# A change to a kernel

A Trainium2 kernel in raw Bass. Each change is traced through the code before it is run; then its result is given, and at the end why.

## The inputs

From the reference program:

~~~python
kernel_name = 'mk_vit_tower_d1_tok_img1024_r4_2910c6'
~~~

The reference program's inputs, by name, type and shape:

~~~text
x: float32 [32, 512, 256, 4]
L0_tok_weight: float32 [256, 4]
L0_tok_weighted_sum: float32 [256, 256]
L0_attn_Wq: float32 [256, 256]
L0_attn_bq: float32 [256]
L0_attn_Wk: float32 [256, 256]
L0_attn_bk: float32 [256]
L0_attn_Wv: float32 [256, 256]
L0_attn_bv: float32 [256]
L0_attn_Wo: float32 [256, 256]
L0_attn_bo: float32 [256]
L0_attn_Wpk: float32 [256, 256]
L0_attn_bpk: float32 [256]
L0_attn_Wpq: float32 [256, 256]
L0_attn_bpq: float32 [256]
L0_attn_rel_emb: float32 [128, 256]
L0_attn_ln_g: float32 [256]
L0_attn_ln_b: float32 [256]
L0_ffn_router_w: float32 [256, 8]
L0_ffn_router_b: float32 [8]
L0_ffn_w1: float32 [8, 256, 1024]
L0_ffn_b1: float32 [8, 1024]
L0_ffn_w2: float32 [8, 1024, 256]
L0_ffn_b2: float32 [8, 256]
~~~

## The kernel

This version passes the check below. Parts that the changes do not touch are left out, as marked.

~~~python
from contextlib import ExitStack
import numpy as np
import concourse.bass as bass
from concourse import mybir
F32 = mybir.dt.float32
BF16 = mybir.dt.bfloat16
I32 = mybir.dt.int32
U32 = mybir.dt.uint32
ALU = mybir.AluOpType
ACT = mybir.ActivationFunctionType
AX = mybir.AxisListType
P = 128
S = 512
H = 256
# ... lines 15 to 18 left out
HC = H // P
# ... lines 20 to 22 left out
NE = 8
TOPK = 512
FC = DFF // P
CT = TOPK // P
# ... lines 27 to 29 left out
TW = 2 * TLOW
# ... lines 31 to 34 left out
SIDE_A = (0, 0, 0, 1, 1, 2)
SIDE_B = (0, 1, 2, 0, 1, 0)
RUNS = ((0, 3), (3, 5), (5, 6))
ST = SLOTS * HD
PLAIN = 3
TERMS = 6
ROWS = ST + TERMS + PLAIN
# ... lines 42 to 47 left out
HIGHS = 8
# ... lines 49 to 56 left out
BITS = 30
OCT = P // NH
def after(eng, sem, count):
    if not isinstance(count, int) or count > 0:
        eng.wait_ge(sem, count)
def settled(eng, sem, count, passed):
    after(eng, sem, count)
    if not isinstance(count, int):
        eng.sem_inc(passed, 1)
def peeled(eng, steps, body, each=1):
    rounds = steps // each
    assert rounds * each == steps
    for e in range(each):
        body(e, e == steps - 1)
    if rounds > 2:
        with eng.Fori(1, rounds - 1, 1) as i:
            for e in range(each):
                body(each * i + e, False)
    if rounds > 1:
        for at in range(steps - each, steps):
            body(at, at == steps - 1)
def build(nc, io, B):
    T = B * S
    NT = T // P
    with ExitStack() as top:
        def sem(name):
            return top.enter_context(nc.semaphore(name))
        def dram(name, shape, dt=F32):
            return nc.dram_tensor(name, shape, dt).ap()
        passed = sem("passed")
# ... lines 87 to 97 left out
        with ExitStack() as ctx:
            project(nc, io, B, ctx, sem, passed, d_tab, d_plain, d_stack, d_kterm, d_v, d_h)
        with ExitStack() as ctx:
            attend(nc, io, B, ctx, sem, passed, d_tab, d_plain, d_stack, d_kterm, d_v, d_skew, d_ctx)
        with ExitStack() as ctx:
            scores = ctx.enter_context(nc.sbuf_tensor("scores", [P, NE, NT], F32))
            with ExitStack() as inner:
                output(nc, io, B, inner, sem, passed, scores, d_h, d_ctx, d_xg)
            chosen = ctx.enter_context(nc.sbuf_tensor("chosen", [P, NE, CT], U32))
            w1, w2, b2 = (ctx.enter_context(nc.sbuf_tensor(name, shape, F32)) for name, shape in (
                ("w1", [P, 2, HC, DFF]), ("w2", [P, 2, FC, H]), ("b2", [P, 2, H])))
            w_in = [sem(f"e_w_in{u}") for u in range(2)]
# ... lines 110 to 113 left out
            with ExitStack() as inner:
                choose(nc, io, NT, inner, sem, passed, scores, chosen, d_scores, d_floor, load_expert)
            with ExitStack() as inner:
                experts(nc, io, T, inner, sem, passed, chosen, d_xg, w1, w2, b2, w_in, load_expert)
def project(nc, io, B, ctx, sem, passed, d_tab, d_plain, d_stack, d_kterm, d_v, d_h):
    def sb(name, shape, dt=F32):
        return ctx.enter_context(nc.sbuf_tensor("p_" + name, shape, dt))
    def ps(name, shape):
        return ctx.enter_context(nc.psum_tensor("p_ps_" + name, shape, F32))
# ... lines 123 to 132 left out
    x_in = [sem(f"p_x_in{u}") for u in range(2)]
    with ExitStack() as tctx:
        def tsb(name, shape, dt=F32):
            return tctx.enter_context(nc.sbuf_tensor("t_" + name, shape, dt))
        def tps(name, shape):
            return tctx.enter_context(nc.psum_tensor("t_ps_" + name, shape, F32))
# ... lines 139 to 144 left out
        pick = tsb("pick", [P, 2, TW])
# ... lines 146 to 160 left out
        t_low = tps("low", [2 * NH, 2 * TW])
        t_in, t_const, t_dve, t_pe, t_pool, t_out = (
            sem("t_" + n) for n in ("in", "const", "dve", "pe", "pool", "out"))
# ... lines 164 to 179 left out
        with nc.Block() as block:
            @block.sync
            def _(sp):
                for dst, src in loads:
                    sp.dma_start(dst[:], src).then_inc(t_in, 16)
                for u in range(2):
                    sp.dma_start(xt[:, u], xT[u].rearrange("d (c p) s -> p (d c) s", p=P)).then_inc(x_in[u], 16)
                sp.wait_ge(t_dve, 26)
                for w in range(2):
                    for c in range(HC):
                        sp.dma_start(d_tab[w, :, c * P:(c + 1) * P, :].rearrange("t p x -> p t x"),
                                     parts[:, w, c]).then_inc(t_out, 16)
                sp.dma_start(d_plain.rearrange("t h x -> h t x"), plain_parts[:]).then_inc(t_out, 16)
                sp.wait_ge(t_out, 16 * (2 * HC + 1))
            @block.gpsimd
            def _(pool):
                nc.gpsimd.memset(minus_half[:], -0.5).then_inc(t_const, 1)
                pool.wait_ge(t_const, 1)
                pool.wait_ge(t_dve, 3)
                nc.gpsimd.tensor_tensor(rstd[:, 1:2], rstd[:, 0:1], minus_half[:, 0:1],
                                        ALU.pow).then_inc(t_pool, 1)
            @block.vector
            def _(dve):
                done = [0]
                def step(ins, wait=True):
                    done[0] += 1
                    ins.then_inc(t_dve, 1)
                    if wait:
                        dve.wait_ge(t_dve, done[0])
# ... lines 209 to 235 left out
                for c in range(HC):
                    for side in range(2):
                        ins = nc.vector.tensor_scalar(
# ... lines 239 to 241 left out
                for c in range(HC):
                    ins = nc.vector.tensor_scalar(own_low[:, c], own[:, c], consts[:, 0, c, 0:1], None, ALU.mult)
# ... lines 244 to 254 left out
            def _(pe):
# ... lines 256 to 266 left out
                for w in range(2):
                    for c in range(HC):
                        of = pos[:, w, c * P:(c + 1) * P]
# ... lines 270 to 298 left out
    (h_done, h_kept, st_done, mo_done, ve_done, rs_done, xn_done, turn_done, turnA, turnD,
     qk_done, qk_kept, t_done, t_kept, low_done, mid_done, parts_done, v_done, v_kept,
     v_const) = (sem("p_" + n) for n in (
# ... lines 302 to 304 left out
    h_out = [sem(f"p_h_out{u}") for u in range(2)]
    v_out, t_out = sem("p_v_out"), sem("p_t_out")
    parts_out = [sem(f"p_parts_out{u}") for u in range(2)]
    DMAS = 2 * len(RUNS) * HC
    CH = 2 * HC
    pairs = B // 2
    with nc.Block() as block:
        @block.sync
        def _(sp):
            def body(i, last):
                for u in range(2):
# ... lines 316 to 326 left out
                    for c in range(HC):
                        to = d_stack[n, c * NH // HC:(c + 1) * NH // HC].rearrange("h d j x -> (h d) j x")
                        for j0, j1 in RUNS:
                            of = part_q[:, u, SIDE_A[j0], c].unsqueeze(1).to_broadcast([P, j1 - j0, S])
                            sp.dma_start(to[:, j0:j1, 0:S], of).then_inc(parts_out[u], 16)
# ... lines 332 to 342 left out
        def _(pe):
# ... lines 344 to 353 left out
            def turn(n):
# ... lines 355 to 357 left out
                for c in range(HC):
                    for t in range(QT):
                        mm = pe.transpose(m_turn[:, c, t * P:(t + 1) * P], xn[:, t, c * P:(c + 1) * P], ident[:])
                    mm.then_inc(turn_done, 1)
# ... lines 362 to 400 left out
            def body(i, last):
                batch(2 * i, i, 0, True)
                batch(2 * i + 1, i, 1, not last)
            peeled(pe, pairs, body)
        @block.scalar
        def _(act):
            def keep_h(n, i, u, half):
# ... lines 408 to 411 left out
                nc.scalar.activation(h_sb[:, u, 2 * half:2 * half + 2], m_h[:, 2 * half:2 * half + 2],
                                     ACT.Identity).then_inc(h_kept, 1)
            def keep_turned(n):
                after(act, turn_done, HC * n + 1)
                nc.scalar.activation(xnT[:, 0], m_turn[:, 0], ACT.Identity).then_inc(turnA, 1)
            def keep_qk(n, i, u, m):
# ... lines 418 to 425 left out
                if m < HC:
                    nc.scalar.activation(full_q[:, c], src, ACT.Identity, bias=qk_bias[:, 0, c:c + 1])
                    ins = nc.scalar.activation(part_q[:, u, 0, c], src, ACT.Identity,
                                               bias=qk_bias[:, 0, c:c + 1])
                else:
                    for out in (full_k[:, c], part_k[:, u, 0, c]):
                        ins = nc.scalar.activation(out, src, ACT.Identity, bias=qk_bias[:, 2, c:c + 1])
                ins.then_inc(qk_kept, 1)
            def keep_terms(n):
# ... lines 435 to 438 left out
                nc.scalar.activation(part_t[:, 0], m_t[:], ACT.Identity, bias=kterm_bias[:]).then_inc(t_kept, 1)
# ... lines 440 to 452 left out
            def body(i, last):
                batch(2 * i, i, 0, True)
                batch(2 * i + 1, i, 1, not last)
            peeled(act, pairs, body)
        @block.gpsimd
        def _(pool):
# ... lines 459 to 477 left out
            def body(i, last):
                batch(2 * i, 0, True)
                batch(2 * i + 1, 1, not last)
            peeled(pool, pairs, body)
        @block.vector
        def _(dve):
# ... lines 484 to 493 left out
            def norm(n, u):
                after(dve, rs_done, n + 1)
                after(dve, turn_done, HC * n)
                for t in range(QT):
                    ins = nc.vector.tensor_scalar(xn[:, t], h_sb[:, u, t], moments[:, t, 0:1], rstd[:, t:t + 1],
                                                  ALU.subtract, ALU.mult)
                ins.then_inc(xn_done, 1)
            def keep_turned(n):
                after(dve, turn_done, HC * n + 2)
                nc.vector.tensor_copy(xnT[:, 1], m_turn[:, 1]).then_inc(turnD, 1)
            def keep_v(n, half):
# ... lines 505 to 507 left out
                nc.vector.tensor_tensor(
# ... lines 509 to 511 left out
                    ALU.add).then_inc(v_kept, 1)
            def split(n, u, m):
                c = m % HC
                after(dve, low_done, (CH + 1) * n + m + 1)
                if m < HC:
                    a, mid, low = rest_q[:, c], part_q[:, u, 1, c], part_q[:, u, 2, c]
                elif m < CH:
                    a, mid, low = rest_k[:, c], part_k[:, u, 1, c], part_k[:, u, 2, c]
                else:
                    a, mid, low = full_t[:], part_t[:, 1], part_t[:, 2]
                nc.vector.tensor_copy(mid, a).then_inc(mid_done, 1)
                after(dve, mid_done, (CH + 1) * n + m + 1)
                nc.vector.tensor_tensor(low, a, mid, ALU.subtract).then_inc(parts_done, 1)
# ... lines 525 to 545 left out
            def body(i, last):
                batch(2 * i, 0, True)
                batch(2 * i + 1, 1, not last)
            peeled(dve, pairs, body)
def attend(nc, io, B, ctx, sem, passed, d_tab, d_plain, d_stack, d_kterm, d_v, d_skew, d_ctx):
    def sb(name, shape, dt=F32):
        return ctx.enter_context(nc.sbuf_tensor("a_" + name, shape, dt))
    def ps(name, shape, dt=F32):
        return ctx.enter_context(nc.psum_tensor("a_ps_" + name, shape, dt))
# ... lines 555 to 562 left out
    high = sb("high", [P, HIGHS, 2, QT - 1])
# ... lines 564 to 573 left out
    const_in, past_in, zeroed, zeroed_p, past_kept = (
        sem("a_" + n) for n in ("const_in", "past_in", "zeroed", "zeroed_p", "past_kept"))
    stack_in = [sem(f"a_stack_in{u}") for u in range(SR)]
    values_in = [sem(f"a_values_in{u}") for u in range(2)]
    skew_out = [sem(f"a_skew_out{u}") for u in range(2)]
    bias_in = [sem(f"a_bias_in{u}") for u in range(AHEAD)]
    (tab_done, tab_kept, high_kept, parted, filled, s_done, s_kept, lowered, turn_done, turned,
     pv_done, ctx_kept, ctx_out) = (sem("a_" + n) for n in (
# ... lines 582 to 599 left out
    with nc.Block() as block:
        @block.sync
        def _(sp):
# ... lines 603 to 652 left out
            def body(b, last):
                for hh in range(NH):
                    n = NH * b + hh
                    if not (last and hh + NEXT >= NH):
                        m = hh + NEXT
                        read_tables(n + NEXT, b + m // NH, m % NH)
                    if hh % SH == 0:
                        g = hh // SH + SR - 1
                        if not (last and g >= NS):
                            settled(sp, s_done, QT * n, passed)
                            load_stack(b + g // NS, g % NS)
                    if not (last and hh + LEAD >= NH):
                        write_tables(n + LEAD, (hh + LEAD) % NH, hh + LEAD)
                    if hh == TURN + GH and not early(b, hh, NH):
                        settled(sp, pv_done, n - hh, passed)
                        load_values(b, 1)
                    if hh == NH // 2 + TURN + GH and not last:
                        settled(sp, pv_done, n - TURN - GH, passed)
                        load_values(b + 1, 0)
                    if hh % GH == (KEPT + 1) % GH and not early(b, hh, KEPT):
                        store_ctx(b, (hh - KEPT) // GH)
# ... lines 674 to 678 left out
        def _(pool):
# ... lines 680 to 690 left out
            def part(n, b, hh):
# ... lines 692 to 694 left out
                for at, t in ((FAR, 2), (FAR + 1, 3)):
                    ins = nc.gpsimd.tensor_copy(bias[:, r + at:r + at + t - 1],
                                                high[:, v, 0, t - 1:t].unsqueeze(2).to_broadcast([P, t - 1, P]))
                ins.then_inc(parted, 1)
                for out, of, right, count in (
# ... lines 700 to 704 left out
                    nc.gpsimd.affine_select(
                        blocks(r + out[0], (out[1], count)), blocks(r + of, (2, count)),
                        pattern=[[0, count], [-sign, P]], base=0, channel_multiplier=sign,
                        compare_op=ALU.is_gt if right else ALU.is_ge, fill=none).then_inc(parted, 1)
# ... lines 709 to 713 left out
            def body(b, last):
                for hh in range(NH):
                    n = NH * b + hh
                    if not (last and hh + LEAD >= NH):
                        keep_high(n + LEAD, hh + LEAD)
                    if not (last and hh + NEXT >= NH):
                        part(n + NEXT, b + (hh + NEXT) // NH, (hh + NEXT) % NH)
            peeled(pool, B, body, EACH)
        @block.tensor
        def _(pe):
            def tables(n, b, hh, part):
# ... lines 725 to 728 left out
                for k in range(2):
                    at = (S if w else 0) + (2 * half + k) * P
                    rows = ROWS if w else ST
# ... lines 732 to 752 left out
            def turn(n, hh, k):
# ... lines 754 to 759 left out
                mm.then_inc(turn_done, 1)
# ... lines 761 to 776 left out
            def body(b, last):
                for hh in range(NH):
                    n, m = NH * b + hh, hh + LEAD
                    for t in range(QT):
                        scores(n, hh, t)
                        if t == 0 and not early(b, hh, TURN + GH):
                            k, at = (hh - TURN) % GH, hh - TURN - (hh - TURN) % GH - GH
                            context(n - TURN - k - GH, b - 1 if at < 0 else b, at % NH // GH, k)
                        if not early(b, hh, TURN):
                            turn(n - TURN, (hh - TURN) % NH, t)
                        if t < 2 and not (last and m >= NH):
                            for part in (2 * t, 2 * t + 1):
                                tables(n + LEAD, b + m // NH, m % NH, part)
# ... lines 790 to 797 left out
        def _(act):
# ... lines 799 to 811 left out
            def keep_context(b, g):
                after(act, pv_done, GH * (NG * b + g + 1))
                after(act, ctx_out, 16 * (NG * b + g))
                nc.scalar.activation(ctx_sb[:, g % 2], m_ctx[:], ACT.Identity).then_inc(ctx_kept, 1)
# ... lines 816 to 818 left out
            def body(b, last):
                for hh in range(NH):
                    n, m = NH * b + hh, hh + LEAD
                    for t in range(QT):
                        if t == 2 and hh % GH == KEPT % GH and not early(b, hh, KEPT):
                            keep_context(b, (hh - KEPT) // GH)
                        if not early(b, hh, TURN):
                            exponent(n - TURN, (hh - TURN) % NH, t)
                        if t < 2 and not (last and m >= NH):
                            for part in (2 * t, 2 * t + 1):
                                keep_tables(n + LEAD, m, part)
# ... lines 830 to 836 left out
        def _(dve):
# ... lines 838 to 845 left out
            def fill(n, hh):
# ... lines 847 to 849 left out
                for w, (at, step) in enumerate(((LEFT[0], LEFT[1] - LEFT[0]), (RAW[1] + 1, 2))):
                    nc.vector.copy_predicated(
                        blocks(r + at, (step, QT - 1)), m_past[:, w].unsqueeze(1).to_broadcast([P, QT - 1, P]),
                        high[:, v, w].unsqueeze(2).to_broadcast([P, QT - 1, P])).then_inc(filled, 1)
# ... lines 854 to 871 left out
            def body(b, last):
                for hh in range(NH):
                    n = NH * b + hh
                    for t in range(QT):
                        add_bias(n, hh, t)
                        if t:
                            lower(n, hh, t - 1)
                        if t == 1 and not (last and hh == NH - 1):
                            fill(n + 1, (hh + 1) % NH)
                    lower(n, hh, QT - 1)
# ... lines 882 to 885 left out
def output(nc, io, B, ctx, sem, passed, scores, d_h, d_ctx, d_xg):
    def sb(name, shape, dt=F32):
        return ctx.enter_context(nc.sbuf_tensor("o_" + name, shape, dt))
    def ps(name, shape):
        return ctx.enter_context(nc.psum_tensor("o_ps_" + name, shape, F32))
    BUFS = 4
# ... lines 892 to 898 left out
    c_in, ctxn = sb("c_in", [P, BUFS, HC, S]), sb("ctxn", [P, 2, HC, S])
# ... lines 900 to 906 left out
    half_set, heads_in, heads_kept, wo_in, const_in = (
        sem("o_" + n) for n in ("half_set", "heads_in", "heads_kept", "wo_in", "const_in"))
    sums_in = [sem(f"o_sums_in{o}") for o in range(B // OCT)]
    c_loaded, h_loaded, h_stored, xg_stored = ([sem(f"o_{n}{u}") for u in range(BUFS)]
                                               for n in ("c_loaded", "h_loaded", "h_stored", "xg_stored"))
    (inverted, cut, share_done, scaled, o_done, h_added, h_done, st_done, mo_done, ve_done, rs_done, centred,
     xn_done, turn_done, turned, r_done, soft, exp_done, xg_done) = (sem("o_" + n) for n in (
# ... lines 914 to 919 left out
    with nc.Block() as block:
        @block.sync
        def _(sp):
# ... lines 923 to 973 left out
        def _(pool):
# ... lines 975 to 977 left out
            def add_bias(n):
                u = n % BUFS
                pool.wait_ge(h_loaded[u], 16 * (n // BUFS + 1))
                nc.gpsimd.tensor_tensor(h_in[:, u], h_in[:, u], bo_row[:].unsqueeze(1).to_broadcast([P, QT, H]),
                                        ALU.add).then_inc(h_added, 1)
# ... lines 983 to 997 left out
        def _(pe):
# ... lines 999 to 1013 left out
            def turn(n, u):
                after(pe, xn_done, n + 1)
                after(pe, turned, HC * n)
                for c in range(HC):
# ... lines 1018 to 1020 left out
                    mm.then_inc(turn_done, 1)
# ... lines 1022 to 1048 left out
        def _(act):
            def norm(n):
# ... lines 1051 to 1053 left out
                for t in range(QT):
                    ins = nc.scalar.activation(xg[:, u, t, 0:H], h_new[:, u, t], ACT.Identity,
                                               bias=minus_mean[:, v, t:t + 1])
                ins.then_inc(centred, 1)
                after(act, centred, n + 1)
                for t in range(QT):
                    ins = nc.scalar.activation(xg[:, u, t, 0:H], xg[:, u, t, 0:H], ACT.Identity,
                                               scale=rstd[:, v, t:t + 1])
                ins.then_inc(xn_done, 1)
            act.wait_ge(heads_in, 16)
            nc.scalar.activation(heads[:], heads_f[:], ACT.Identity).then_inc(heads_kept, 1)
            norm(0)
            norm(1)
            for n in range(B):
                for c in range(HC):
                    act.wait_ge(turn_done, HC * n + c + 1)
                    after(act, r_done, n)
                    nc.scalar.activation(xT[:, c], m_turn[:, c], ACT.Identity).then_inc(turned, 1)
# ... lines 1072 to 1076 left out
        def _(dve):
# ... lines 1078 to 1094 left out
            def scale(n, c):
# ... lines 1096 to 1101 left out
            def moments_of(n):
# ... lines 1103 to 1106 left out
                nc.vector.tensor_tensor(h_new[:, u], m_o[:, v], h_in[:, u], ALU.add).then_inc(h_done, 1)
# ... lines 1108 to 1117 left out
            def soft_scores(n, u):
                def step(ins, k):
                    ins.then_inc(soft, 1)
                    after(dve, soft, SOFT * n + k)
# ... lines 1122 to 1128 left out
                step(nc.vector.tensor_reduce(total[:], expd[:], AX.X, ALU.add), 4)
                step(nc.vector.reciprocal(share[:], total[:]), 5)
                nc.vector.tensor_tensor(xg[:, u, :, H:], expd[:], share[:].unsqueeze(2).to_broadcast([P, QT, NE]),
                                        ALU.mult).then_inc(xg_done, 1)
                step(nc.vector.tensor_tensor(scores[:, :, QT * n:QT * (n + 1)].rearrange("p e t -> p t e"), expd[:],
                                             share[:].unsqueeze(2).to_broadcast([P, QT, NE]), ALU.mult), 6)
            invert(0)
            cut_up(0)
            for n in range(3):
                for c in range(HC):
                    scale(n, c)
# ... lines 1140 to 1144 left out
            for n in range(B):
                if n + 3 < B:
                    scale(n + 3, 0)
                if n + 2 < B:
                    moments_of(n + 2)
                if n + 3 < B:
                    scale(n + 3, 1)
                soft_scores(n, n % BUFS)
                o = n // OCT + 1
                if n % OCT == 1 and o < octets:
                    invert(o)
                if n % OCT == 3 and o < octets:
                    cut_up(o)
def choose(nc, io, NT, ctx, sem, passed, scores, chosen, d_scores, d_floor, load_expert):
    def sb(name, shape, dt=F32):
        return ctx.enter_context(nc.sbuf_tensor("c_" + name, shape, dt))
    def ps(name, shape):
        return ctx.enter_context(nc.psum_tensor("c_ps_" + name, shape, F32))
    ET = NE * NT
    before = sb("before", [P, P], BF16)
    ones = sb("ones", [P, P], BF16)
    before_f, place = sb("before_f", [P, P]), sb("place", [P, 2, NT])
    group = sb("group", [P, P])
    CH = P // NE
    spread = sb("spread", [P, P // CH, NT])
# ... lines 1170 to 1176 stand in the diff
    mask = sb("mask", [P, NE, NT], BF16)
    above, equal = sb("above", [P, NE, NT]), sb("equal", [P, NE, NT])
    run, rank, sel = sb("run", [P, NE, NT]), sb("rank", [P, NE, NT]), sb("sel", [P, NE, NT])
    LOW = 32
    HIGH = TOPK // LOW
    iota, iotas = sb("iota", [P, P]), sb("iotas", [P, LOW, NT], BF16)
# ... lines 1183 to 1201 stand in the diff
            sp.dma_start(d_scores, scores[:]).then_inc(scores_out, 16)
            for dst, src in ((before_f, io["before"]), (iota, io["iota"]), (place, io["place"]),
                             (group, io["group"])):
                sp.dma_start(dst[:], src).then_inc(c_in, 16)
            sp.wait_ge(scores_out, 16)
            for e in range(NE):
                sp.dma_start(spread[e * CH:(e + 1) * CH],
# ... lines 1209 to 1225 stand in the diff
                pe.wait_ge(c_dve, ready)
                flat = mask[:].rearrange("p e t -> p (e t)")
                for g in range(ET // GB):
# ... lines 1229 to 1240 stand in the diff
            def step(ins):
                count[0] += 1
# ... lines 1243 to 1250 stand in the diff
            nc.vector.tensor_copy(iotas[:], iota[:, 0:LOW].unsqueeze(2).to_broadcast([P, LOW, NT]))
            nc.vector.tensor_copy(tile_of[:], place[:, 0])
# ... lines 1253 to 1270 stand in the diff
            step(nc.vector.tensor_scalar(pair[:, 1:2], m_count[:], -1.0, float(TOPK), ALU.mult, ALU.add))
            dve.wait_ge(floors_in, 16)
            by_expert = floors[:].rearrange("p (e c) k -> p e c k", c=CH)[:, :, 0]
            floor, room = (by_expert[:, :, k:k + 1].to_broadcast([P, NE, NT]) for k in range(2))
            step(nc.vector.tensor_tensor(above[:], scores[:], floor, ALU.is_gt))
            nc.vector.tensor_tensor(equal[:], scores[:], floor, ALU.is_equal)
            step(nc.vector.tensor_tensor(mask[:], scores[:], floor, ALU.is_equal))
            def ranks():
                below = m_below[:].rearrange("p g x -> p (g x)")
                every = m_all[:].rearrange("p g x -> p (g x)")
                flat = lambda x: x[:].rearrange("p e t -> p (e t)")
                step(nc.vector.tensor_copy(flat(run), every))
                step(nc.vector.tensor_tensor_scan(flat(rank), flat(restart), flat(run), 0.0, ALU.mult, ALU.add))
                step(nc.vector.tensor_tensor(flat(rank), flat(rank), flat(run), ALU.subtract))
                step(nc.vector.tensor_tensor(flat(rank), flat(rank), below, ALU.add))
            dve.wait_ge(c_pe, BITS + 2)
            ranks()
            step(nc.vector.tensor_tensor(sel[:], rank[:], room, ALU.is_lt))
            step(nc.vector.tensor_tensor(sel[:], sel[:], equal[:], ALU.mult))
            step(nc.vector.tensor_tensor(mask[:], sel[:], above[:], ALU.add))
            dve.wait_ge(c_pe, BITS + 3)
            ranks()
            step(nc.vector.tensor_tensor(sel[:], sel[:], above[:], ALU.add))
            step(nc.vector.scalar_tensor_tensor(rank[:], rank[:], 1.0, sel[:], ALU.add, ALU.mult))
            step(nc.vector.tensor_scalar_add(rank_i[:], rank[:], -1.0))
            nc.vector.tensor_scalar(digit[:, 0], rank_i[:], LOW - 1, None, ALU.bitwise_and)
            step(nc.vector.tensor_scalar(digit[:, 1], rank_i[:], LOW.bit_length() - 1, None,
# ... lines 1298 to 1322 stand in the diff
        return ctx.enter_context(nc.sbuf_tensor("e_" + name, shape, dt))
    def ps(name, shape):
# ... lines 1325 to 1339 stand in the diff
    with nc.Block() as block:
        @block.sync
        def _(sp):
            sp.dma_start(ident[:], io["ident"]).then_inc(const_in, 16)
            sp.dma_start(b1[:], io["b1T"]).then_inc(const_in, 16)
            def body(i, last):
                for u in range(2):
                    if not last:
                        settled(sp, ready, CT * (2 * i + u + 1), passed)
                        load_expert(sp, 2 * i + u + 2, u)
# ... lines 1350 to 1377 stand in the diff
            def turn(e, i, u):
                after(pe, rows_in[u], 16 * CT * (i + 1))
                after(pe, turnA, e)
                after(pe, turnD, e)
                for c in range(HC):
                    for t in range(CT):
                        mm = pe.transpose(m_turn[:, c, t * P:(t + 1) * P], rows[:, u, t, c * P:(c + 1) * P],
                                          ident[:])
                    mm.then_inc(turn_done, 1)
            turn(0, 0, 0)
            def body(i, last):
                for u in range(2):
                    e = 2 * i + u
                    after(pe, w_in[u], 16 * W * (i + 1))
                    after(pe, turnA, e + 1)
                    after(pe, turnD, e + 1)
                    for f in range(FC):
                        after(pe, one_kept, FC * e + f - 1)
                        for c in range(HC):
                            mm = pe.matmul(m_1[:, f % 2], w1[:, u, c, f * P:(f + 1) * P], rowsT[:, c],
                                           start=(c == 0), stop=(c == HC - 1))
                        mm.then_inc(one_done, 1)
                    if not (last and u == 1):
                        turn(e + 1, i + u, 1 - u)
                    after(pe, one_kept, FC * (e + 1))
                    for t in range(CT):
                        after(pe, two_kept, CT * e + t - 1)
                        for f in range(FC):
                            mm = pe.matmul(m_2[:, t % 2, 0:H], hidden[:, f, t * P:(t + 1) * P], w2[:, u, f],
                                           start=(f == 0), stop=(f == FC - 1))
                        mm.then_inc(two_done, 1)
            peeled(pe, NE // 2, body)
        @block.scalar
        def _(act):
            act.wait_ge(const_in, 32)
            def keep_turned(e):
                after(act, turn_done, HC * e + 1)
                nc.scalar.activation(rowsT[:, 0], m_turn[:, 0], ACT.Identity).then_inc(turnA, 1)
            keep_turned(0)
            def body(i, last):
                for u in range(2):
                    e = 2 * i + u
                    after(act, two_done, CT * e)
                    for f in range(FC):
                        after(act, one_done, FC * e + f + 1)
                        nc.scalar.activation(hidden[:, f], m_1[:, f % 2], ACT.Relu,
                                             bias=b1[:, e, f:f + 1]).then_inc(one_kept, 1)
                    if not (last and u == 1):
                        keep_turned(e + 1)
            body(0, False)
            for i in range(1, NE // 2):
# ... lines 1429 to 1449 stand in the diff
                                                ).then_inc(two_kept, 1)
# ... lines 1451 to 1457 stand in the diff
                body(i, i == NE // 2 - 1)
            dve.wait_ge(added, 16 * CT * NE)
def distances():
    d = np.arange(1 - S, S)
    mid, reach = SPAN // 2, NP
    a = np.abs(d).astype(np.float64)
    far = np.ceil(np.log(np.maximum(a, 1) / mid) / np.log((reach - 1) / mid) * (mid - 1) - 1e-6) + mid
    bucket = np.where(a <= mid, d, far * np.sign(d)).astype(np.int64)
    return np.clip(bucket + SPAN, 0, NP - 1)
def shape_constants(B):
    row = distances()
    low, high = row[0], row[-1]
    assert (row[:S - TLOW] == low).all() and (row[S - 2 + TLOW:] == high).all()
    pick = np.zeros((P, 2, TW), np.float32)
    for x in range(TW):
        d = x - TLOW
        for w, of in ((0, -d), (1, d)):
            pick[row[of + S - 1], w, x] += 1
            pick[low, w, x] -= 1
    ends = np.zeros((P, 2), np.float32)
    ends[low, 0] = ends[high, 1] = 1
# ... lines 1479 to 1482 left out
    place = np.stack([np.broadcast_to(np.arange(B * QT, dtype=np.float32), (P, B * QT)),
# ... lines 1484 to 1488 left out
    return {"heads": heads, "pick": pick, "ends": ends, "own": own, "ident": np.eye(P, dtype=np.float32),
            "past": np.stack([p[None, :] < p[:, None], p[None, :] >= p[:, None]], 1).astype(np.int32),
            "group": (p[:, None] * NE // P == p[None, :] * NE // P).astype(np.float32),
            "before": (p[:, None] < p[None, :]).astype(np.float32),
            "iota": np.ascontiguousarray(np.broadcast_to(p.astype(np.float32), (P, P))),
            "place": np.ascontiguousarray(place)}
def kernel(**inputs):
# ... lines 1496 to 1498 left out
    B = g["x"].shape[0]
# ... lines 1500 to 1514 left out
    result = run_bass_kernel_spmd(nc, [{"in_" + k: a for k, a in arrays.items()}], core_ids=[0])
    return result.results[0]["out"]
~~~

## The check

Each version is built for the chip and then run in the instruction-level simulator with its race detector on. The run must end, and the outputs must be finite and agree with the reference within bounds. A version can fail by a data race, a semaphore race, a deadlock, NaN or inf, wrong values, a read of memory that it has not written, or a refusal by the build. The simulator fills memory that was never written with NaN and refuses most reads of bytes that still belong to an earlier tile.

## Change 1, to the kernel above

~~~diff
--- before.py
+++ after.py
@@ -1170,7 +1170,8 @@
     marks = sb("marks", [P, P // CH, NT])
     pair = sb("pair", [P, 2])
     least = pair[:, 0:1].bitcast(I32)
-    trial, bit, enough = sb("trial", [P, 1], I32), sb("bit", [P, 1], I32), sb("enough", [P, 1], I32)
+    trial, either = sb("trial", [P, BITS], I32), sb("either", [P, BITS], I32)
+    bits, enough = sb("bits", [P, BITS], I32), sb("enough", [P, BITS], I32)
     held = sb("held", [P, 1])
     floors = sb("floors", [P, P, 2])
     restart = sb("restart", [P, NE, NT])
@@ -1183,19 +1184,22 @@
     rank_i, digit = sb("rank_i", [P, NE, NT], I32), sb("digit", [P, 2, NE, NT], I32)
     low, high = sb("low", [P, NE, NT], BF16), sb("high", [P, NE, NT], BF16)
     tile_of = sb("tile_of", [P, NT], BF16)
-    hot_low = sb("hot_low", [P, 2, LOW, NT], BF16)
-    hot_high = sb("hot_high", [P, 2, HIGH, NT], BF16)
-    what = sb("what", [P, 2, 2, HIGH, NT], BF16)
-    index = sb("index", [LOW, NE, HIGH])
+    hot_low = sb("hot_low", [P, 2, 2, LOW, NT], BF16)
+    hot_high = sb("hot_high", [P, 2, 2, HIGH, NT], BF16)
+    what = sb("what", [P, 2, 2, 2, HIGH, NT], BF16)
+    index = sb("index", [2 * LOW, NE // 2, HIGH])
     m_count = ps("m_count", [P, 1])
     GB = min(ET, S)
     m_below, m_all = ps("m_below", [P, ET // GB, GB]), ps("m_all", [P, ET // GB, GB])
-    m_list = ps("m_list", [LOW, NE, 2, HIGH])
-    (c_in, c_dve, c_pe, c_hot, c_listed, scores_out, spread_in, floor_out, floors_in) = (
-        sem("c_" + n) for n in ("in", "dve", "pe", "hot", "listed", "scores_out", "spread_in", "floor_out",
+    m_list = ps("m_list", [2 * LOW, NE // 2, 2, 2, HIGH])
+    (c_in, c_dve, c_pe, c_hot, c_what, c_listed, scores_out, spread_in, floor_out, floors_in) = (
+        sem("c_" + n) for n in ("in", "dve", "pe", "hot", "what", "listed", "scores_out", "spread_in", "floor_out",
                                 "floors_in"))
-    ROUND = 5
-    START = 4
+    START = 5
+    FIRST, ROUND, LAST = 5, 6, 4
+    END = START + FIRST + ROUND * (BITS - 2) + LAST
+    def round_start(r):
+        return START + (FIRST + ROUND * (r - 1) if r else 0)
     with nc.Block() as block:
         @block.sync
         def _(sp):
@@ -1209,17 +1213,17 @@
                              d_scores.rearrange("(c r) e t -> e c r t", c=CH)[e]).then_inc(spread_in, 16)
             for e in range(2):
                 load_expert(sp, e, e)
-            sp.wait_ge(c_dve, START + ROUND * BITS + 2)
+            sp.wait_ge(c_dve, END + 2)
             sp.dma_start(d_floor, pair[:]).then_inc(floor_out, 16)
             sp.wait_ge(floor_out, 16)
             sp.dma_start(floors[:], d_floor.partition_broadcast(P)).then_inc(floors_in, 16)
         @block.tensor
         def _(pe):
             pe.wait_ge(c_dve, START)
-            with pe.Fori(0, BITS, 1) as r:
-                after(pe, c_dve, START + ROUND * r + 2)
+            for r in range(BITS):
+                pe.wait_ge(c_dve, round_start(r) + 1)
                 pe.matmul(m_count[:], group[:], held[:], start=True, stop=True).then_inc(c_pe, 1)
-            base = START + ROUND * BITS
+            base = END
             pe.wait_ge(c_dve, base + 1)
             pe.matmul(m_count[:], group[:], held[:], start=True, stop=True).then_inc(c_pe, 1)
             for stage, ready in ((0, base + 4), (1, base + 11)):
@@ -1229,12 +1233,22 @@
                     pe.matmul(m_below[:, g], before[:], flat[:, g * GB:(g + 1) * GB], start=True, stop=True)
                     mm = pe.matmul(m_all[:, g], ones[:], flat[:, g * GB:(g + 1) * GB], start=True, stop=True)
                 mm.then_inc(c_pe, 1)
-            for e in range(NE):
-                pe.wait_ge(c_hot, 4 * (e + 1))
+            for q in range(NE // 2):
+                pe.wait_ge(c_hot, 6 * (q + 1))
+                pe.wait_ge(c_what, 2 * (q + 1))
                 for t in range(NT):
-                    mm = pe.matmul(m_list[:, e], hot_low[:, e % 2, :, t], what[:, e % 2, :, :, t],
+                    mm = pe.matmul(m_list[:, q], hot_low[:, q % 2, :, :, t], what[:, q % 2, :, :, :, t],
                                    start=(t == 0), stop=(t == NT - 1), skip_group_check=True)
                 mm.then_inc(c_listed, 1)
+        @block.scalar
+        def _(act):
+            act.wait_ge(c_in, 64)
+            for e in range(NE):
+                u, v = e // 2 % 2, e % 2
+                after(act, c_listed, e // 2 - 1)
+                act.wait_ge(c_hot, 3 * e + 1)
+                nc.scalar.activation(what[:, u, v, 1], hot_high[:, u, v], ACT.Identity, scale=place[:, 1, 0:1]
+                                     ).then_inc(c_what, 1)
         @block.vector
         def _(dve):
             count = [0]
@@ -1243,8 +1257,10 @@
                 ins.then_inc(c_dve, 1)
                 dve.wait_ge(c_dve, count[0])
             nc.vector.memset(least, 0)
-            nc.vector.memset(bit[:], 1 << (BITS - 1))
-            nc.vector.memset(restart[:], 1.0)
+            for r in range(BITS):
+                nc.vector.memset(bits[:, r:r + 1], 1 << (BITS - 1 - r))
+            nc.vector.memset(trial[:, 0:1], 1 << (BITS - 1))
+            step(nc.vector.memset(restart[:], 1.0))
             step(nc.vector.memset(rank[:], 0.0))
             step(nc.vector.memset(restart[:, :, 0:1], 0.0))
             dve.wait_ge(c_in, 64)
@@ -1253,18 +1269,31 @@
             step(nc.vector.memset(ones[:], 1.0))
             step(nc.vector.tensor_copy(before[:], before_f[:]))
             dve.wait_ge(spread_in, 16 * NE)
-            with dve.Fori(0, BITS, 1) as r:
-                def chain(ins, k):
-                    ins.then_inc(c_dve, 1)
-                    settled(dve, c_dve, START + ROUND * r + k, passed)
-                chain(nc.vector.tensor_tensor(trial[:], least, bit[:], ALU.bitwise_or), 1)
-                chain(nc.vector.tensor_scalar(marks[:], spread[:], trial[:].bitcast(F32), 0.0, ALU.is_ge, ALU.add,
-                                              accum_out=held[:]), 2)
-                chain(nc.vector.tensor_scalar(bit[:], bit[:], 1, None, ALU.logical_shift_right), 3)
-                after(dve, c_pe, r + 1)
-                chain(nc.vector.tensor_scalar(enough[:], m_count[:], float(TOPK), None, ALU.is_ge), 4)
-                chain(nc.vector.copy_predicated(least, enough[:], trial[:]), 5)
-            count[0] = START + ROUND * BITS
+            def mark(ins):
+                count[0] += 1
+                ins.then_inc(c_dve, 1)
+            def keep(r):
+                nc.vector.copy_predicated(least, enough[:, r:r + 1], trial[:, r:r + 1]).then_inc(c_dve, 1)
+                count[0] += 1
+            for r in range(BITS):
+                assert count[0] == round_start(r)
+                now = trial[:, r:r + 1]
+                mark(nc.vector.tensor_scalar(marks[:], spread[:], now.bitcast(F32), 0.0, ALU.is_ge, ALU.add,
+                                             accum_out=held[:]))
+                if r:
+                    keep(r - 1)
+                if r + 1 < BITS:
+                    bit = bits[:, r + 1:r + 2]
+                    mark(nc.vector.tensor_tensor(either[:, r:r + 1], now, bit, ALU.bitwise_or))
+                    dve.wait_ge(c_dve, count[0] - 1)
+                    mark(nc.vector.tensor_tensor(trial[:, r + 1:r + 2], least, bit, ALU.bitwise_or))
+                dve.wait_ge(c_pe, r + 1)
+                step(nc.vector.tensor_scalar(enough[:, r:r + 1], m_count[:], float(TOPK), None, ALU.is_ge))
+                if r + 1 < BITS:
+                    step(nc.vector.copy_predicated(trial[:, r + 1:r + 2], enough[:, r:r + 1], either[:, r:r + 1]))
+            keep(BITS - 1)
+            dve.wait_ge(c_dve, count[0])
+            assert count[0] == END
             step(nc.vector.tensor_scalar(marks[:], spread[:], pair[:, 0:1], 0.0, ALU.is_gt, ALU.add,
                                          accum_out=held[:]))
             dve.wait_ge(c_pe, BITS + 1)
@@ -1298,25 +1327,27 @@
                                          ALU.arith_shift_right))
             nc.vector.tensor_copy(low[:], digit[:, 0])
             step(nc.vector.tensor_copy(high[:], digit[:, 1]))
+            of = lambda digits, e, n: digits[:, e].unsqueeze(1).to_broadcast([P, n, NT])
             for e in range(NE):
-                u = e % 2
-                if e >= 2:
-                    dve.wait_ge(c_listed, e - 1)
-                of = lambda digits, n: digits[:, e].unsqueeze(1).to_broadcast([P, n, NT])
-                nc.vector.tensor_tensor(hot_high[:, u], iotas[:, 0:HIGH], of(high, HIGH), ALU.is_equal
+                q, u, v = e // 2, e // 2 % 2, e % 2
+                after(dve, c_listed, q - 1)
+                after(dve, c_what, 2 * (q - 1))
+                nc.vector.tensor_tensor(hot_high[:, u, v], iotas[:, 0:HIGH], of(high, e, HIGH), ALU.is_equal
                                         ).then_inc(c_hot, 1)
-                nc.vector.tensor_tensor(hot_low[:, u], iotas[:], of(low, LOW), ALU.is_equal).then_inc(c_hot, 1)
-                dve.wait_ge(c_hot, 4 * e + 1)
-                nc.vector.tensor_tensor(what[:, u, 0], hot_high[:, u],
+                nc.vector.tensor_tensor(hot_low[:, u, v], iotas[:], of(low, e, LOW), ALU.is_equal).then_inc(c_hot, 1)
+                dve.wait_ge(c_hot, 3 * e + 1)
+                nc.vector.tensor_tensor(what[:, u, v, 0], hot_high[:, u, v],
                                         tile_of[:].unsqueeze(1).to_broadcast([P, HIGH, NT]), ALU.mult
                                         ).then_inc(c_hot, 1)
-                nc.vector.tensor_scalar(what[:, u, 1], hot_high[:, u], place[:, 1, 0:1], None, ALU.mult
-                                        ).then_inc(c_hot, 1)
-            dve.wait_ge(c_listed, NE)
-            step(nc.vector.tensor_copy(index[:], m_list[:, :, 1]))
-            step(nc.vector.scalar_tensor_tensor(index[:], m_list[:, :, 0], float(P), index[:], ALU.mult, ALU.add))
-            for g in range(P // LOW):
-                ins = nc.vector.tensor_copy(chosen[g * LOW:(g + 1) * LOW], index[:, :, g * CT:(g + 1) * CT])
+            dve.wait_ge(c_listed, NE // 2)
+            for v in range(2):
+                rows = slice(v * LOW, (v + 1) * LOW)
+                step(nc.vector.tensor_copy(index[rows], m_list[rows, :, v, 1]))
+                step(nc.vector.scalar_tensor_tensor(index[rows], m_list[rows, :, v, 0], float(P), index[rows],
+                                                    ALU.mult, ALU.add))
+                for g in range(P // LOW):
+                    ins = nc.vector.tensor_copy(chosen[g * LOW:(g + 1) * LOW, v:NE:2],
+                                                index[rows, :, g * CT:(g + 1) * CT])
             step(ins)
 def experts(nc, io, T, ctx, sem, passed, chosen, d_xg, w1, w2, b2, w_in, load_expert):
     def sb(name, shape, dt=F32):
@@ -1325,15 +1356,15 @@
         return ctx.enter_context(nc.psum_tensor("e_ps_" + name, shape, F32))
     ident = sb("ident", [P, P])
     b1 = sb("b1", [P, NE, FC])
-    index, gate = sb("index", [P, 2, CT], U32), sb("gate", [P, 2, CT])
+    gate = sb("gate", [P, 2, CT])
     rows, rowsT = sb("rows", [P, 2, CT, XG]), sb("rowsT", [P, HC, TOPK])
     hidden = sb("hidden", [P, FC, TOPK])
     result = sb("result", [P, 2, CT, H])
     m_turn, m_1, m_2 = ps("m_turn", [P, HC, TOPK]), ps("m_1", [P, 2, TOPK]), ps("m_2", [P, 2, H * 2])
     const_in = sem("e_const_in")
     rows_in = [sem(f"e_rows_in{u}") for u in range(2)]
-    (picked, gated, turn_done, turnA, turnD, one_done, one_kept, two_done, two_kept, ready, added) = (
-        sem("e_" + n) for n in ("picked", "gated", "turn_done", "turnA", "turnD", "one_done", "one_kept",
+    (gated, turn_done, turnA, turnD, one_done, one_kept, two_done, two_kept, ready, added) = (
+        sem("e_" + n) for n in ("gated", "turn_done", "turnA", "turnD", "one_done", "one_kept",
                                 "two_done", "two_kept", "ready", "added"))
     out_rows = io["out"].rearrange("b s o -> (b s) o")
     W = 3
@@ -1350,28 +1381,28 @@
             peeled(sp, NE // 2, body)
         @block.gpsimd
         def _(pool):
-            def gather(e, i, u):
-                settled(pool, picked, e + 1, passed)
+            def gather(e):
+                u = e % 2
+                after(pool, turn_done, HC * (e - 1))
+                after(pool, gated, e - 1)
                 for c in range(CT):
                     nc.gpsimd.indirect_dma_start(
                         out=rows[:, u, c], out_offset=None, in_=d_xg,
-                        in_offset=bass.IndirectOffsetOnAxis(ap=index[:, u, c:c + 1], axis=0)
+                        in_offset=bass.IndirectOffsetOnAxis(ap=chosen[:, e, c:c + 1], axis=0)
                     ).then_inc(rows_in[u], 16)
-            def add_to_out(e, u):
+            def add_to_out(e):
+                after(pool, added, 16 * CT * e)
                 for c in range(CT):
-                    settled(pool, ready, CT * e + c + 1, passed)
+                    pool.wait_ge(ready, CT * e + c + 1)
                     nc.gpsimd.indirect_dma_start(
-                        out=out_rows, out_offset=bass.IndirectOffsetOnAxis(ap=index[:, u, c:c + 1], axis=0),
-                        in_=result[:, u, c], in_offset=None, compute_op=ALU.add).then_inc(added, 16)
-                settled(pool, added, 16 * CT * (e + 1), passed)
-            gather(0, 0, 0)
-            def body(i, last):
-                gather(2 * i + 1, i, 1)
-                add_to_out(2 * i, 0)
-                if not last:
-                    gather(2 * i + 2, i + 1, 0)
-                add_to_out(2 * i + 1, 1)
-            peeled(pool, NE // 2, body)
+                        out=out_rows, out_offset=bass.IndirectOffsetOnAxis(ap=chosen[:, e, c:c + 1], axis=0),
+                        in_=result[:, e % 2, c], in_offset=None, compute_op=ALU.add).then_inc(added, 16)
+            gather(0)
+            gather(1)
+            for e in range(NE):
+                if e + 2 < NE:
+                    gather(e + 2)
+                add_to_out(e)
         @block.tensor
         def _(pe):
             pe.wait_ge(const_in, 32)
@@ -1429,21 +1460,18 @@
                 body(i, i == NE // 2 - 1)
         @block.vector
         def _(dve):
-            def pick(e, u):
-                if not (isinstance(e, int) and e < 2):
-                    after(dve, added, 16 * CT * (e - 1))
-                nc.vector.tensor_copy(index[:, u], chosen[:, e]).then_inc(picked, 1)
             def keep_turned(e, u):
                 after(dve, turn_done, HC * e + 2)
                 nc.vector.tensor_copy(rowsT[:, 1], m_turn[:, 1]).then_inc(turnD, 1)
+                after(dve, ready, CT * (e - 1))
                 nc.vector.tensor_copy(gate[:, u], rows[:, u, :, H + e]).then_inc(gated, 1)
             def body(i, last):
                 for u in range(2):
                     e = 2 * i + u
                     if not (last and u == 1):
-                        pick(e + 1, 1 - u)
                         keep_turned(e + 1, 1 - u)
                     after(dve, gated, e + 1)
+                    after(dve, added, 16 * CT * (e - 1))
                     for t in range(CT):
                         after(dve, two_done, CT * e + t + 1)
                         nc.vector.tensor_tensor(result[:, u, t], m_2[:, t % 2, 0:H], b2[:, u], ALU.add
@@ -1451,7 +1479,6 @@
                         after(dve, two_kept, CT * e + t + 1)
                         nc.vector.tensor_scalar(result[:, u, t], result[:, u, t], gate[:, u, t:t + 1], None,
                                                 ALU.mult).then_inc(ready, 1)
-            pick(0, 0)
             keep_turned(0, 0)
             body(0, False)
             for i in range(1, NE // 2):
~~~

### Trace

1. The hunks in order.
 - `trial`, `either`, `bits` and `enough` become [P, BITS]. `hot_low`, `hot_high` and `what` gain a pair axis. `index` and `m_list` become 64 partitions by four pairs. `c_what` is new. `START`, `FIRST`, `ROUND` and `LAST` are recounted.
 - SP waits for `END + 2`. PE unrolls the bit rounds, and its list loop runs over q. A scalar block is new. The DVE search is unrolled and speculative.
 - The one-hot loop is paired, and `chosen` is written in two halves.
 - In `experts`, `index` and `picked` go. `gather` and `add_to_out` read `chosen` directly, with new waits, and `pick` goes from DVE.

2. `c_dve` before the rounds: the steps are the full `restart` memset 1, `rank` 2, `restart[:, :, 0:1]` 3, `ones` 4 and `before` 5. That equals `START = 5`.
 - Round 0: `mark` 6, `either` 7, `trial` 8, `enough` 9, predicated copy 10. This is five, `FIRST`.
 - Round 1: `mark` 11, `keep(0)` 12, `either` 13, `trial` 14, `enough` 15, copy 16. This is six, `ROUND`.
 - Round 29 starts at 5+5+6*28 = 178: `mark` 179, `keep(28)` 180, `enough` 181, then `keep(29)` 182. `END` = 5+5+168+4 = 182. The asserts hold.
 - After it come `marks` 183 and `pair[:, 1:2]` 184, which is SP's `END + 2`. `above` is 185 and `mask` 186, which is PE's `base + 4`. Four rank steps and three more give 193, which is `base + 11`.

3. Does speculation read a stale `least`? In round 1 the count is 13 after `either`, and `dve.wait_ge(c_dve, count[0] - 1)` waits for 12, which is `keep(0)`. VectorE is a strict FIFO by the Trainium skill's PSUM page, so 12 cannot be reached by `either` in its place. Then `trial[2] = least | bits[2]`.
 - If `enough[1]` holds, `either[1] = trial[1] | bits[2]` replaces it. That is exactly the old new-`least` or bit. Otherwise `least`, holding decisions through round 0, is right.
 - `step(enough)` waits for everything before it, `either` and `trial` included, so the predicated copy has landed inputs. Its own step lands before the next `mark` reads `trial[r+1]`.

4. Can unwaited neighbours collide? `mark` writes `marks` and `held` and reads `trial[r]`. `keep(r-1)` writes `pair[:, 0:1]` and reads `trial[r-1]` and `enough[r-1]`. `either` writes its own column. All are disjoint.
 - Two successive `mark` instructions have full steps between them.
 - `held` is rewritten only after `dve.wait_ge(c_pe, r + 1)` of the preceding round, so PE has read it.
 - `m_count` is rewritten by PE after `round_start(r) + 1`, later than the step that read it in round r-1. No bank conflict follows.
 - Each column of `bits` is memset, `trial[0]` too, and the first step's wait completes after those on the FIFO. Others are written before being read.

5. One-hot buffers: DVE increments `c_hot` three times per expert: `hot_high` 3e+1, `hot_low` 3e+2, `what[...,0]` 3e+3. For q=0 PE needs 6 and `c_what` 2; for q=3 it needs 24 and 8. These match the totals.
 - ACT reads `hot_high` after 3e+1, and `place` after `c_in` 64, which is four DMAs of 16. It writes k=1 while DVE writes k=0, so the bytes differ.
 - Reuse at q=2, u=0: DVE waits for `c_listed` 1 and `c_what` 2, so both PE and ACT have finished pair 0. ACT itself waits for `c_listed` 1 at e=4. At q=3 the waits are 2 and 4, and pair 1 is free.
 - Waiting cycle? ACT for e needs only `hot_high(e)` and pair q-2. DVE needs pair q-2. PE needs pair q. Progress is forward only.

6. The list matmul: stationary is `[P, 2, LOW]`, 64 columns at even step NT. Moving is `[P, 2, 2, HIGH]`, 64 columns. The output `m_list[:, q]` is 64 by 64 fp32. `m_list` is 4*64*4 = 1024 bytes, one bank.
 - Does `start` at t=0 of q=1 hurt q=0? Pair 0's accumulation is already complete, and the skill's PSUM page says only bits are cleared, not data. DVE reads after `c_listed` 4, so PE is away from the bank.
 - The two off-diagonal blocks are unused. `m_list[rows, :, v, 1]` is the partition number and `[..., 0]` the tile number, matching `what`.

7. `index[rows]` for v=1 starts at partition 32, as does its PSUM input, so only one SBUF tensor is an input. `chosen[g*32:.., v:NE:2]` is [32, 4, CT], and the source is [32, 4, 4]. Expert 2q+v receives pair q. Each copy follows the step that landed `index[rows]`. The final `step(ins)` is last on the FIFO and covers the seven unincremented copies.

8. Space: the growth is 320*NT bytes (128 from `hot_low`, 64 from `hot_high`, 128 from `what`). NT is T // P with T = B * S, which is 128 for B of 32. For NT of 128 the growth is 40 KiB, and a rough sum with DFF near 1024 comes near 180 KiB against about 208.

9. Gathers: `gather(2)` waits for `turn_done` 2 and `gated` 1, the PE and DVE readers of `rows[:, 0]` for expert 0. `gather(7)` waits for 12 and 6, covering expert 5. `turn_done` follows PE's wait on `rows_in[u]`, so two gathers never share a semaphore in flight there. `gather(1)` uses the other slot. DVE's gate read is ordered by `turn_done` after PE's rows wait. `chosen` was finished in the previous block and is never rewritten.

10. Adds: do experts race on the same output row? `after(pool, added, 16 * CT * e)` makes all earlier accumulates land before expert e's first. Within one expert the ranks select distinct tokens, so indices do not repeat across its four DMAs.
 - `result[:, u]` reuse: DVE at expert e waits for 16*CT*(e-1), which is 64 at e=2. Expert 1's adds cannot supply part of that 64, since they issue only after 64. At e=7 it is 384, likewise guarded.
 - `gate` reuse: `keep_turned(e)` waits for `ready` CT*(e-1), the last use for e-2. DVE indices are Python integers, so zero and negative counts are skipped.

11. Deadlock over the new pool order? It is G0, G1, G2, A0, G3, A1, and so on. G2 needs turn 0 and gate 0, before any add. G3 is behind A0, which needs expert 0's results. PE finishes expert 0 needing only turn 1, hence G1. Expert 1 needs turn 2, already issued as G2. G7 needs turn 5 and gate 5 and follows A4; PE's turn 5 needs G5, issued before A3. DVE's gate 5 is in body 4, whose predecessors need adds only through expert 1. No cycle. The closing wait for 16*CT*NE is kept, so the last adds drain.

12. The riskiest new access is the speculative `trial[r+1]` read of `least`, closed by the `count[0] - 1` wait. Next is ACT's read of `hot_high`, closed by `c_what`. What remains is space and builder acceptance of the two-axis stationary operand. The forecast is a pass.

Verdict before the run: it passes the check (chance of passing: 86 in 100).

### Result

The version passed the check. It also gave the right result on a Trainium2 chip.

## Why change 1 passed

A near version failed with a data race:

~~~text
RaceCondition: Single-core race (core 0)
WRITE(e_gate) without proper synchronization with prior op READ(e_gate) which is DVE instruction #8994, but this WRITE is only synchronized with DVE instructions through #8993.
Prior Instruction I-38030 : DVE TensorScalarPtr wait:S[e_two_kept]>=4 out=[dt.float32@e_result_set+768:[[2048, 128], [1, 256]]] in=[dt.float32@e_result_set+768:[[2048, 128], [1, 256]], dt.float32@e_gate_set+3:[[8, 128], [1, 1]]] op0=AluOpType.mult reverse0=False op1=AluOpType.bypass reverse1=False apply_transpose=False is_tensor_scalar_addr=False is_scalar_tensor_tensor=False is_tensor_tensor_scan=False negate_second_output=False  update:S[e_ready]++1
[cut]
~~~

From that version to this one:

~~~diff
--- before.py
+++ after.py
@@ -1464,4 +1464,5 @@
                 after(dve, turn_done, HC * e + 2)
                 nc.vector.tensor_copy(rowsT[:, 1], m_turn[:, 1]).then_inc(turnD, 1)
+                after(dve, ready, CT * (e - 1))
                 nc.vector.tensor_copy(gate[:, u], rows[:, u, :, H + e]).then_inc(gated, 1)
             def body(i, last):
~~~

The easiest place to break is the reuse of `gate`. Before the change, `pick(e + 1, 1 - u)` made DVE wait on `added`: 64 before `keep_turned(2, 0)`. Pool issued the last of those adds only after `ready` reached 4, so expert 0's last multiply had read `gate[:, 0]`. The change removes `pick`, and the `added` wait now stands after `keep_turned`. What orders the reuse is `after(dve, ready, CT * (e - 1))`, which is 4 for e=2.

The near version lacks only that line. Its message names a prior multiply waiting on `e_two_kept>=4`, reading `e_gate_set+3` and writing `e_result_set+768`: slot 0, t=3, expert 0. The unordered write is therefore likely expert 2's gate copy. The `turn_done` wait of 6 comes from PE and says nothing of that multiply's completion, and #8993 is likely the add before it.

The deciding rule comes from the message: a DVE write after a DVE read of the same bytes needs a wait or an explicit drain covering the reader, and queue order does not count. The skill page measures only same-engine read-after-write; for this direction the near version on a chip is not run.

The other new reuses hold through `c_listed`, `c_what`, `turn_done`, `gated` and `added`.

The trace in hindsight. The forecast was right. Step 10 decided it: `keep_turned(e)` waits for `ready` CT*(e-1), which covers the last multiply of expert e-2, and the same step closes the reuse of `result`. Step 12 did not name the gate among the riskiest accesses, though step 10 closes it.

The recounts agree: `END` 182, `c_hot` 24, `c_what` 8, `m_list` 1024 bytes, `added` 384 at e=7.

Step 8 rested on a guessed sum near 180 KiB. The pass settles that the space suffices and that the builder accepts the two-axis stationary operand, the doubts left in step 12.

To carry over. When a change removes a copy step and the wait inside it, list every small buffer which that wait also protected, here `gate`, and check that a wait on its last reader stands before each rewrite, even when reader and writer share VectorE.
